# A change to a kernel

A Trainium2 kernel in raw Bass. Each change is traced through the code before it is run; then its result is given, and at the end why.

## The inputs

The reference program's inputs, by name, type and shape:

~~~text
x: float32 [16, 256, 256]
cond_1024: float32 [16, 256]
L0_cond_weight_matrix: float32 [512, 256]
L0_cond_W_proj: float32 [256, 256]
L0_cond_b_proj: float32 [256]
L0_ffn_w_gate: float32 [768, 256]
L0_ffn_w_up: float32 [768, 256]
L0_ffn_w_down: float32 [256, 768]
L1_cond_W_z: float32 [256, 256]
L1_cond_U_z: float32 [256, 256]
L1_cond_C_z: float32 [256, 256]
L1_cond_b_z: float32 [256]
L1_cond_W_r: float32 [256, 256]
L1_cond_U_r: float32 [256, 256]
L1_cond_C_r: float32 [256, 256]
L1_cond_b_r: float32 [256]
L1_cond_W: float32 [256, 256]
L1_cond_U: float32 [256, 256]
L1_cond_C: float32 [256, 256]
L1_cond_b: float32 [256]
L1_ffn_gate_w: float32 [256, 8]
L1_ffn_c_fc: float32 [8, 256, 1024]
L1_ffn_fc_bias: float32 [8, 1, 1024]
L1_ffn_c_proj: float32 [8, 1024, 256]
L1_ffn_proj_bias: float32 [8, 1, 256]
~~~

## The kernel

This version passes the check below. Parts that the changes do not touch are left out, as marked.

~~~python
from contextlib import ExitStack
import numpy as np
import concourse.bass as bass
from concourse import mybir
F32 = mybir.dt.float32
F16 = mybir.dt.float16
I16 = mybir.dt.int16
U16 = mybir.dt.uint16
U32 = mybir.dt.uint32
ALU = mybir.AluOpType
ACT = mybir.ActivationFunctionType
X = mybir.AxisListType.X
P = 128
BATCH, STEPS, D = 16, 256, 256
N = BATCH * STEPS
K = D // P
F = 768
FO = F // P
BLK = 512
NB = N // BLK
# ... lines 21 to 23 left out
E, TOPK = 8, 2
H = 4 * D
HM = H // P
CAP = int(1.25 * N * TOPK / E)
CT = CAP // P
SLOT_TILES = E * CT
QMAX = 32767.0
TINY = 1e-12
SC = 256.0
# ... lines 33 to 36 left out
C_ID, C_BLESS, C_BSAME, C_TLESS, C_IOTA, C_EIDX, C_EOFF, C_TILE, C_P1, C_DUM, C_END = np.cumsum(
# ... lines 38 to 53 left out
class Chain:
    def __init__(self, eng, sem, base=0):
        self.eng, self.sem, self.base, self.n = eng, sem, base, 0
    def link(self, ins):
        ins.then_inc(self.sem, 1)
        self.n += 1
    def wait(self):
        self.eng.wait_ge(self.sem, self.base + self.n)
# ... lines 62 to 64 left out
class Space:
    def __init__(self, nc, ctx, tag):
        self.nc, self.ctx, self.tag = nc, ctx, tag
    def sb(self, name, shape, dt):
        return self.ctx.enter_context(self.nc.sbuf_tensor(f"{self.tag}_{name}", shape, dt))
    def ps(self, name, shape, dt=F32):
        return self.ctx.enter_context(self.nc.psum_tensor(f"{self.tag}_ps_{name}", shape, dt))
    def sem(self, name):
        return self.ctx.enter_context(self.nc.semaphore(f"{self.tag}_{name}"))
def pair_products(wh, wl, xh, xl):
    return ((wh, xh), (wl, xh), (wh, xl))
def stage_logits(nc, a, keep):
    x0h, x0l, wTh, wTl, scal, cst = keep["x0h"], keep["x0l"], keep["wTh"], keep["wTl"], keep["scal"], keep["cst"]
    with ExitStack() as ctx:
# ... lines 79 to 85 left out
        xin = s.sb("xin", [P, 2, K, BLK], F32)
# ... lines 87 to 96 left out
        d_small, d_w = s.sem("d_small"), s.sem("d_w")
        d_x = [s.sem(f"d_x{i}") for i in range(2)]
        u_mm, u_done, v_mm, v_done = s.sem("u_mm"), s.sem("u_done"), s.sem("v_mm"), s.sem("v_done")
        L_mm, L_read, dq, w_deq = s.sem("L_mm"), s.sem("L_read"), s.sem("dq"), s.sem("w_deq")
        w_tr, w_hi, w_lo = s.sem("w_tr"), s.sem("w_hi"), s.sem("w_lo")
        mx_own, mx_all, sc_own, sc_done = s.sem("mx_own"), s.sem("mx_all"), s.sem("sc_own"), s.sem("sc_done")
        q_done, hi_done, lo_done, pad = s.sem("q_done"), s.sem("hi_done"), s.sem("lo_done"), s.sem("pad")
        NG = WCOLS // BLK
        def source(n):
            if n < 2 * K * FO:
                mat, k, o = n // (K * FO), n % (K * FO) // FO, n % FO
# ... lines 108 to 110 left out
        with nc.Block() as block:
            @block.sync
            def _(sp):
                sp.dma_start(cst[:], a["consts"]).then_inc(d_small, 16)
# ... lines 115 to 118 left out
                xT = a["xT"].rearrange("(k p) n -> p k n", p=P)
                with sp.Fori(0, NB // 2) as i:
                    for par in range(2):
                        sp.wait_ge(L_mm, 2 * i + par + 1)
                        sp.dma_start(xin[:, par], xT[:, :, bass.ds((2 * i + par) * BLK, BLK)]).then_inc(d_x[par], 16)
            @block.scalar
            def _(act):
# ... lines 126 to 136 left out
                act.activation(vT[:], ps_set[:, K * BATCH:2 * K * BATCH], ACT.Copy).then_inc(v_done, 1)
                for g in range(NG):
                    act.wait_ge(w_tr, g + 1)
                    act.activation(wTh[:, g * BLK:(g + 1) * BLK], ps_w[g % 2][:], ACT.Copy).then_inc(w_hi, 1)
                with act.Fori(0, NB) as j:
                    act.wait_ge(q_done, j + 1)
                    act.activation(x0h[:, :, bass.ds(j * BLK, BLK)], q[:],
                                   ACT.Copy).then_inc(hi_done, 1)
            @block.tensor
            def _(pe):
# ... lines 147 to 159 left out
                pe.sem_inc(L_mm, 2)
                with pe.Fori(0, NB // 2) as i2:
                    for par in range(2):
                        pe.wait_ge(d_x[par], 16 * i2 + 16)
                        pe.wait_ge(L_read, 2 * i2 + par + 1)
# ... lines 165 to 170 left out
                for g in range(NG):
                    if g >= 2:
                        pe.wait_ge(w_lo, g - 1)
                    for n in range(4):
                        c0 = source(4 * g + n)
                        i = pe.transpose(ps_w[g % 2][:, n * P:(n + 1) * P], wraw[:, c0:c0 + P], cst[:, C_ID:C_ID + P])
                    i.then_inc(w_tr, 1)
            @block.gpsimd
            def _(pool):
                pool.memset(x0h[:, :, N:N + P], 0.0).then_inc(pad, 1)
                pool.memset(x0l[:, :, N:N + P], 0.0).then_inc(pad, 1)
                pool.wait_ge(mx_own, 1)
                pool.partition_all_reduce(allmax[:, 1:2], allmax[:, 0:1], P, bass.bass_isa.ReduceOp.max).then_inc(mx_all, 1)
                pool.wait_ge(pad, 2)
            @block.vector
            def _(dve):
                c = Chain(dve, dq)
                dve.sem_inc(L_read, 2)
# ... lines 189 to 191 left out
                wide = [P, WCOLS // QBLOCK, QBLOCK]
                c.step(dve.tensor_reduce(wscale[:, 0], w3, X, ALU.max, apply_absolute_value=True))
                c.step(dve.tensor_scalar(wscale[:, 1], wscale[:, 0], 1.0 / 7.0, TINY, ALU.mult, ALU.max))
                c.step(dve.reciprocal(wscale[:, 2], wscale[:, 1]))
                c.step(dve.tensor_scalar(wscale[:, 3], wscale[:, 1], SC, None, ALU.mult))
                c.step(dve.tensor_tensor(w3, w3, wscale[:, 2].unsqueeze(2).to_broadcast(wide), ALU.mult))
                c.step(dve.tensor_scalar(wint[:], wraw[:], 7.0, -8.0, ALU.min, ALU.max))
                dve.tensor_tensor(w3, i3, wscale[:, 3].unsqueeze(2).to_broadcast(wide), ALU.mult).then_inc(w_deq, 1)
                dve.wait_ge(v_done, 1)
                with dve.Fori(0, NB // 2) as i2:
                    for par in range(2):
                        j = 2 * i2 + par
                        dve.wait_ge(L_mm, j + 3)
                        for m in range(K):
                            out = L[:, m, bass.ds(j * BLK, BLK)].rearrange("p (t b) -> p t b", b=BATCH)
                            o = dve.tensor_tensor(out, ps_L[par][m][:].rearrange("p (t b) -> p t b", b=BATCH),
                                                  vT[:, m].unsqueeze(1).to_broadcast([P, BLK // BATCH, BATCH]), ALU.add)
                        o.then_inc(L_read, 1)
                        dve.wait_ge(L_read, j + 3)
                        dve.tensor_reduce(blkmax[:, bass.ds(j, 1)], L[:, :, bass.ds(j * BLK, BLK)], mybir.AxisListType.XY, ALU.max,
                                          apply_absolute_value=True).then_inc(sc_own, 1)
                for g in range(NG):
                    dve.wait_ge(w_hi, g + 1)
                    dve.tensor_tensor(wTl[:, g * BLK:(g + 1) * BLK], ps_w[g % 2][:], wTh[:, g * BLK:(g + 1) * BLK],
                                      ALU.subtract).then_inc(w_lo, 1)
                dve.wait_ge(sc_own, NB)
                dve.tensor_reduce(allmax[:, 0:1], blkmax[:], X, ALU.max).then_inc(mx_own, 1)
                dve.wait_ge(mx_all, 1)
                c = Chain(dve, sc_done)
                c.step(dve.tensor_scalar(scal[:, S_X:S_X + 1], allmax[:, 1:2], 1.0 / QMAX, TINY, ALU.mult, ALU.max))
                c.step(dve.reciprocal(scal[:, S_TMP:S_TMP + 1], scal[:, S_X:S_X + 1]))
                dve.sem_inc(lo_done, 1)
                with dve.Fori(0, NB) as j:
                    dve.wait_ge(lo_done, j + 1)
                    dve.tensor_scalar(q[:], L[:, :, bass.ds(j * BLK, BLK)], scal[:, S_TMP:S_TMP + 1], QMAX, ALU.mult,
                                      ALU.min).then_inc(q_done, 1)
                    dve.wait_ge(hi_done, j + 1)
                    dve.tensor_tensor(x0l[:, :, bass.ds(j * BLK, BLK)], q[:], x0h[:, :, bass.ds(j * BLK, BLK)],
                                      ALU.subtract).then_inc(lo_done, 1)
(S_X, S_TMP, S_PU, S_PG, S_UP, S_GATE, S_CUP, S_CGATE, S_G2, S_C2, S_O, S_CO, S_XU, S_ALLU, S_ALLG, S_US2, S_DN, S_R, S_G65,
 S_MXA, S_MXB, S_END) = range(22)
def column(scal, n):
    return scal[:, n:n + 1]
def stage_gate_up(nc, a, keep):
    x0h, x0l, wTh, wTl, scal = keep["x0h"], keep["x0l"], keep["wTh"], keep["wTl"], keep["scal"]
    qup, R = keep["qup"], keep["R"]
    RING = 6
    with ExitStack() as ctx:
        s = Space(nc, ctx, "gu")
        unitmax = s.sb("unitmax", [P, 2, NB, FO], F32)
        rmax = s.sb("rmax", [P, NB * FO], F32)
# ... lines 243 to 273 stand in the diff
                pool.partition_all_reduce(scal[:, S_ALLU:S_ALLG + 1], scal[:, S_PU:S_PG + 1], P,
                                          bass.bass_isa.ReduceOp.max).then_inc(all_max, 1)
                pool.wait_ge(r_all, 1)
                pool.partition_all_reduce(column(scal, S_MXB), column(scal, S_MXA), P,
# ... lines 278 to 309 stand in the diff
                c.step(dve.tensor_scalar(column(scal, S_XU), column(scal, S_X), 1.0 / SC, None, ALU.mult))
                c.step(dve.tensor_scalar(scal[:, S_UP:S_GATE + 1], scal[:, S_ALLU:S_ALLG + 1], column(scal, S_XU), 1.0 / QMAX,
                                         ALU.mult, ALU.mult))
                c.step(dve.tensor_scalar(scal[:, S_UP:S_GATE + 1], scal[:, S_UP:S_GATE + 1], TINY, None, ALU.max))
# ... lines 314 to 330 stand in the diff
                c.step(dve.tensor_scalar(column(scal, S_G2), column(scal, S_MXB), column(scal, S_G65), 1.0 / QMAX, ALU.mult, ALU.mult))
                c.step(dve.tensor_scalar(column(scal, S_G2), column(scal, S_G2), TINY, None, ALU.max))
                c.step(dve.reciprocal(column(scal, S_R), column(scal, S_G2)))
                c.step(dve.tensor_tensor(column(scal, S_C2), column(scal, S_R), column(scal, S_G65), ALU.mult))
                c.step(dve.tensor_tensor(column(scal, S_US2), column(scal, S_G2), column(scal, S_UP), ALU.mult))
def stage_product(nc, a, keep):
    scal, qup, R = keep["scal"], keep["qup"], keep["R"]
    PIECE = 1536
    NP = FO * N // PIECE
    with ExitStack() as ctx:
        s = Space(nc, ctx, "pr")
        q2 = [s.sb(f"q2{i}", [P, PIECE], I16) for i in range(2)]
        pmax = s.sb("pmax", [P, NP], F32)
        q2_done, p_done, pm, all_own, all_max, v_sc = (s.sem(n) for n in ("q2_done", "p_done", "pm", "all_own", "all_max", "v_sc"))
        Rf = R[:].rearrange("p o n -> p (o n)")
        uf = qup[:].rearrange("p o n -> p (o n)")
        with nc.Block() as block:
            @block.scalar
            def _(act):
                with act.Fori(0, NP // 2) as i:
                    for par in range(2):
                        n = 2 * i + par
                        act.wait_ge(p_done, n + 1)
                        act.activation(q2[par][:], Rf[:, bass.ds(n * PIECE, PIECE)], ACT.Copy,
                                       scale=column(scal, S_C2)).then_inc(q2_done, 1)
            @block.gpsimd
            def _(pool):
                pool.wait_ge(all_own, 1)
                pool.partition_all_reduce(column(scal, S_MXB), column(scal, S_MXA), P,
                                          bass.bass_isa.ReduceOp.max).then_inc(all_max, 1)
            @block.vector
            def _(dve):
                dve.sem_inc(p_done, 2)
                with dve.Fori(0, NP // 2) as i:
                    for par in range(2):
                        n = 2 * i + par
                        cols = bass.ds(n * PIECE, PIECE)
                        dve.wait_ge(q2_done, n + 1)
                        dve.tensor_tensor(Rf[:, cols], q2[par][:], uf[:, cols], ALU.mult).then_inc(p_done, 1)
                        dve.wait_ge(p_done, n + 3)
                        dve.tensor_reduce(pmax[:, bass.ds(n, 1)], Rf[:, cols], X, ALU.max, apply_absolute_value=True).then_inc(pm, 1)
                dve.wait_ge(pm, NP)
                dve.tensor_reduce(column(scal, S_MXA), pmax[:], X, ALU.max).then_inc(all_own, 1)
                dve.wait_ge(all_max, 1)
                c = Chain(dve, v_sc)
                c.step(dve.tensor_scalar(column(scal, S_O), column(scal, S_MXB), column(scal, S_US2), 1.0 / QMAX, ALU.mult, ALU.mult))
                c.step(dve.tensor_scalar(column(scal, S_O), column(scal, S_O), TINY, None, ALU.max))
                c.step(dve.reciprocal(column(scal, S_R), column(scal, S_O)))
                c.step(dve.tensor_tensor(column(scal, S_CO), column(scal, S_R), column(scal, S_US2), ALU.mult))
                c.step(dve.tensor_scalar(column(scal, S_DN), column(scal, S_O), 1.0 / SC, None, ALU.mult))
def stage_down(nc, a, keep):
    x1h, x1l, wTh, wTl, scal, R, cst = (keep[n] for n in ("x0h", "x0l", "wTh", "wTl", "scal", "R", "cst"))
    D0 = 2 * K * F
# ... lines 384 to 476 stand in the diff
    table = keep["table"]
    G = 3
    R_, Z_, C_ = range(G)
    NC2 = NT // 2
    with ExitStack() as ctx:
        s = Space(nc, ctx, "gru")
        condT = s.sb("condT", [P, K, BATCH], F32)
        raw = s.sb("raw", [P, 2, G, K, D], F32)
        cond_w = s.sb("cond_w", [P, G, K, D], F32)
        bias = s.sb("bias", [P, G * K], F32)
        gwraw = s.sb("gwraw", [P, K, E], F32)
        wh, wl = s.sb("wh", [P, 2, G, K, D], F16), s.sb("wl", [P, 2, G, K, D], F16)
        gwh, gwl = s.sb("gwh", [P, K, E], F16), s.sb("gwl", [P, K, E], F16)
        idh, idsc = s.sb("idh", [P, P], F16), s.sb("idsc", [P, P], F16)
        vf = s.sb("vf", [P, G * K, BATCH], F32)
        vh, vl = s.sb("vh", [P, G * K, BATCH], F16), s.sb("vl", [P, G * K, BATCH], F16)
        xc = [s.sb(f"xc{p}", [P, 2, K, P], F16) for p in range(2)]
        hh = [s.sb(f"hh{p}", [P, K, P], F16) for p in range(2)]
        hl = [s.sb(f"hl{p}", [P, K, P], F16) for p in range(2)]
        Hf = s.sb("Hf", [P, K, BATCH], F32)
        r, z, th, rv, zc, av, mv = (s.sb(n, [P, K, BATCH], F32) for n in ("r", "z", "th", "rv", "zc", "av", "mv"))
        rhh, rhl = s.sb("rhh", [P, K, BATCH], F16), s.sb("rhl", [P, K, BATCH], F16)
        rows = [s.sb(f"rows{p}", [P, 2 * D], F16) for p in range(2)]
        psg = [[s.ps(f"g{g}{p}", [P, BLK]) for p in range(2)] for g in range(G)]
        ps_t = s.ps("t", [P, 2 * BLK], F16)
        ps_l = s.ps("l", [P, BLK])
        d_in, d_tab, rows_free = s.sem("d_in"), s.sem("d_tab"), s.sem("rows_free")
        v_mm, setup, xc_ready, proj_done = s.sem("v_mm"), s.sem("setup"), s.sem("xc_ready"), s.sem("proj_done")
        r_mm, z_mm, c_mm, r_done, z_done, t_done = (s.sem(n) for n in ("r_mm", "z_mm", "c_mm", "r_done", "z_done", "t_done"))
        rh_hi, rh_lo, h_hi, h_lo, dv = (s.sem(n) for n in ("rh_hi", "rh_lo", "h_hi", "h_lo", "dv"))
        tile_mm, lg_read, row_done, init = s.sem("tile_mm"), s.sem("lg_read"), s.sem("row_done"), s.sem("init")
        def cols(step):
            return slice(step * BATCH, (step + 1) * BATCH)
        with nc.Block() as block:
            @block.sync
            def _(sp):
                sp.dma_start(condT[:], a["condT"].rearrange("(k p) b -> p k b", p=P)).then_inc(d_in, 16)
                sp.dma_start(bias[:], a["b_gru"]).then_inc(d_in, 16)
                sp.dma_start(gwraw[:], a["gate_w"].rearrange("(k p) e -> p k e", p=P)).then_inc(d_in, 16)
                for g in range(G):
                    sp.dma_start(cond_w[:, g], a["C_gru"][g].rearrange("(k p) n -> p k n", p=P)).then_inc(d_in, 16)
                    sp.dma_start(raw[:, 0, g], a["U_gru"][g].rearrange("(k p) n -> p k n", p=P)).then_inc(d_in, 16)
                    sp.dma_start(raw[:, 1, g], a["W_gru"][g].rearrange("(k p) n -> p k n", p=P)).then_inc(d_in, 16)
                sp.sem_inc(rows_free, 2)
                with sp.Fori(0, NC2) as i:
                    for par in range(2):
                        c = 2 * i + par
                        sp.wait_ge(row_done, c + 2)
                        sp.dma_start(table[bass.ds(c * P, P), 0:2 * D], rows[par][:].bitcast(U16)).then_inc(d_tab, 16)
                        sp.wait_ge(d_tab, 16 * c + 16)
                        sp.sem_inc(rows_free, 1)
                sp.wait_ge(row_done, NT + 2)
                sp.dma_start(table[NT * P:(NT + 1) * P, 0:2 * D], rows[0][:].bitcast(U16)).then_inc(d_tab, 16)
                sp.wait_ge(d_tab, 16 * (NT + 1))
            @block.gpsimd
            def _(pool):
                def fetch(c, par):
                    pool.tensor_copy(xc[par][:, 0], x1h[:, :, bass.ds(c * P, P)])
                    pool.tensor_copy(xc[par][:, 1], x1l[:, :, bass.ds(c * P, P)]).then_inc(xc_ready, 1)
                fetch(0, 0)
                with pool.Fori(0, NC2) as i:
# ... lines 538 to 542 left out
            def _(pe):
                def share_of_x(par, lo, hi):
                    n = 0
                    for g in range(G):
                        for m in range(K):
                            out = psg[g][par][:, m * P:(m + 1) * P]
                            ms = slice(m * P, (m + 1) * P)
                            todo = [(w, x) for k in range(K) for w, x in
                                    pair_products(wh[:, 1, g, k, ms], wl[:, 1, g, k, ms], xc[par][:, 0, k], xc[par][:, 1, k])]
                            for v in (vh, vl):
                                todo.append((idsc[:], v[:, g * K + m].unsqueeze(1).to_broadcast([P, TILE_STEPS, BATCH])))
                            for j, (w, x) in enumerate(todo):
                                if lo <= n < hi:
                                    o = out.rearrange("p (t b) -> p t b", b=BATCH) if j >= 3 * K else out
                                    ins = pe.matmul(o, w, x, start=(m == 0 and j == 0), stop=True, skip_group_check=True)
                                n += 1
                    if hi == n:
                        ins.then_inc(proj_done, 1)
                def recurrence(g, par, step, high, low, low_ready):
# ... lines 562 to 569 left out
                    for m in range(K):
                        for k in range(K):
                            ins = pe.matmul(outs[m], wh[:, 0, g, k, m * P:(m + 1) * P], low(k), start=False, stop=True,
                                            skip_group_check=True)
                    return ins
                def finished_tile(par):
# ... lines 576 to 579 left out
                    for k in range(K):
                        for h, w in ((hh, gwh), (hl, gwh), (hh, gwl)):
                            ins = pe.matmul(ps_l[:, 0:E], h[par][:, k], w[:, k], start=(n == 0), stop=(n == 3 * K - 1))
                            n += 1
                    ins.then_inc(tile_mm, 1)
                pe.wait_ge(d_in, 192)
                for g in range(G):
                    for m in range(K):
                        for k in range(K):
                            c0 = (g * K + m) * BATCH
                            ins = pe.matmul(ps_l[:, c0:c0 + BATCH], cond_w[:, g, k, m * P:(m + 1) * P], condT[:, k],
                                            start=(k == 0), stop=(k == K - 1))
                ins.then_inc(v_mm, 1)
                pe.wait_ge(setup, 1)
                pe.sem_inc(proj_done, 1)
# ... lines 595 to 624 left out
            def _(act):
# ... lines 626 to 629 left out
                act.sem_inc(row_done, 1)
                with act.Fori(0, NC2) as i:
                    for par in range(2):
                        c = 2 * i + par
                        for st in range(TILE_STEPS):
                            t = TILE_STEPS * c + st
                            act.wait_ge(r_mm, t + 1)
                            act.activation(r[:], gate(R_, par, st), ACT.Sigmoid, scale=INV2).then_inc(r_done, 1)
                            act.wait_ge(z_mm, t + 1)
                            act.activation(z[:], gate(Z_, par, st), ACT.Sigmoid, scale=INV2).then_inc(z_done, 1)
# ... lines 640 to 647 left out
                            act.activation(th[:], gate(C_, par, st), ACT.Tanh, scale=INV2).then_inc(t_done, 1)
# ... lines 649 to 654 left out
            def _(dve):
# ... lines 656 to 674 left out
                dve.tensor_tensor(vl[:], vf[:], vh[:], ALU.subtract).then_inc(setup, 1)
                dve.sem_inc(h_hi, 1)
                dve.sem_inc(h_lo, 1)
                dve.sem_inc(lg_read, 1)
                def logits(c):
                    dve.wait_ge(tile_mm, c + 1)
                    dve.tensor_scalar(Lg[:, bass.ds(c, 1)], ps_l[:, 0:E].unsqueeze(1), INV2, None, ALU.mult).then_inc(lg_read, 1)
                with dve.Fori(0, NC2) as i:
                    for par in range(2):
                        c = 2 * i + par
                        for st in range(TILE_STEPS):
# ... lines 686 to 690 left out
                            dve.tensor_tensor(rhl[:], rv[:], rhh[:], ALU.subtract).then_inc(rh_lo, 1)
                            dve.wait_ge(z_done, t + 1)
                            dve.tensor_scalar(zc[:], z[:], -1.0, 1.0, ALU.mult, ALU.add).then_inc(dv, 1)
# ... lines 694 to 701 left out
                            dve.tensor_tensor(hh[par][:, :, cols(st)], mv[:], av[:], ALU.add).then_inc(h_hi, 1)
                            dve.tensor_tensor(Hf[:], mv[:], av[:], ALU.add).then_inc(dv, 1)
# ... lines 704 to 708 left out
def stage_route(nc, a, keep):
    cst, Lg, table, gidx, sidx = keep["cst"], keep["Lg"], keep["table"], keep["gidx"], keep["sidx"]
# ... lines 711 to 713 left out
    with ExitStack() as ctx:
# ... lines 715 to 735 left out
        ch, exp_in, exp_done, prob_ready, d_prob = (s.sem(n) for n in ("ch", "exp_in", "exp_done", "prob_ready", "d_prob"))
        count_in, ranked, ones_ready, ones_used = (s.sem(n) for n in ("count_in", "ranked", "ones_ready", "ones_used"))
# ... lines 738 to 740 left out
        with nc.Block() as block:
            @block.sync
            def _(sp):
                sp.wait_ge(prob_ready, 1)
                sp.dma_start(table[P:, 2 * D:].rearrange("(i p) c -> p i c", p=P), prob2[:].bitcast(U16)).then_inc(d_prob, 16)
# ... lines 746 to 751 left out
            def _(pe):
# ... lines 753 to 762 left out
                for b in range(NQ // QB):
                    pe.wait_ge(ones_ready, b + 1)
                    for q in range(QB):
                        ins = pe.matmul(ps_i[:, 0:2 * SLOT_TILES], onelo[b % 2][:, q], val[b % 2][:, q].rearrange("p a n -> p (a n)"),
                                        start=(b == 0 and q == 0), stop=(b == NQ // QB - 1 and q == QB - 1))
                    ins.then_inc(ones_used, 1)
            @block.vector
            def _(dve):
# ... lines 771 to 787 left out
                dve.tensor_tensor(pr[:, 0], best[:, 1], best[:, 0], ALU.subtract).then_inc(exp_in, 1)
# ... lines 789 to 798 left out
                dve.sem_inc(count_in, 1)
# ... lines 800 to 805 left out
                dve.tensor_tensor(prob2[:], prob[:], eq[:], ALU.add).then_inc(prob_ready, 1)
# ... lines 807 to 820 left out
                for b in range(NQ // QB):
# ... lines 822 to 833 left out
                    dve.sem_inc(ones_ready, 1)
# ... lines 835 to 842 left out
def stage_experts(nc, a, keep):
    table, gidx, sidx, cst, out = keep["table"], keep["gidx"], keep["sidx"], keep["cst"], a["out"]
    GROUPS = [(0, 4), (4, 4), (8, CT - 8)]
    RFC, RG, RY = 4, 3, 4
    UNITS = len(GROUPS) * HM
    with ExitStack() as ctx:
# ... lines 849 to 869 left out
        d_b, d_w, d_s = s.sem("d_b"), s.sem("d_w"), s.sem("d_s")
        d_g = [s.sem(f"d_g{p}") for p in range(2)]
        idx_in, w_hi, w_lo, xt_mm, xt_done = (s.sem(n) for n in ("idx_in", "w_hi", "w_lo", "xt_mm", "xt_done"))
        fc_mm, gel_done, g_hi, g_lo, y_mm, y1_done, y_done, idr, stored, fb_in, w_in = (
            s.sem(n) for n in ("fc_mm", "gel_done", "g_hi", "g_lo", "y_mm", "y1_done", "y_done", "idr", "stored", "fb_in", "w_in"))
        def order(T, fc, proj):
            T(0), T(1), fc(0), T(2), fc(1), proj(0), fc(2), proj(1), proj(2)
        with nc.Block() as block:
            @block.sync
            def _(sp):
                sp.dma_start(fcb[:], a["fc_bias"]).then_inc(d_b, 16)
                sp.dma_start(pjb[:], a["proj_bias"].partition_broadcast(P)).then_inc(d_b, 16)
                with sp.Fori(0, E + 1) as e:
                    sp.wait_ge(w_lo, 2 * e + 1)
                    sp.dma_start(wst[0][:], a["c_fc"][bass.ds(e % E, 1)].squeeze(0).rearrange("(k p) n -> p k n", p=P)).then_inc(d_w, 16)
                    sp.dma_start(wst[1][:], a["c_proj"][bass.ds(e % E, 1)].squeeze(0).rearrange("(k p) n -> p k n", p=P)).then_inc(d_w, 16)
            @block.gpsimd
            def _(pool):
                def gathers(e, p):
                    n = e % E * CT
                    pool.tensor_copy(gi[p][:], gidx[:, bass.ds(n, CT)]).then_inc(idx_in, 1)
                    pool.tensor_copy(si[p][:], sidx[:, bass.ds(n, CT)]).then_inc(idx_in, 1)
                    pool.wait_ge(idx_in, 2 * e + 2)
                    pool.tensor_copy(fb[p][:], fcb[:, bass.ds(e % E * HM, HM)]).then_inc(fb_in, 1)
# ... lines 894 to 897 left out
                def scatters(e, p):
                    for t in range(CT):
                        n = e * CT + t
                        pool.wait_ge(y_done, n + 3)
                        pool.sem_inc(stored, 1)
                        pool.indirect_dma_start(out=out, out_offset=bass.IndirectOffsetOnAxis(ap=si[p][:, t:t + 1], axis=0),
                                                in_=y[(p * CT + t) % RY][:], in_offset=None, compute_op=ALU.add).then_inc(d_s, 16)
                        pool.wait_ge(d_s, 16 * n + 16)
                def weights(e, visit, p):
                    pool.wait_ge(d_g[p], 16 * CT * visit)
                    pool.tensor_copy(weight[p][:], got[p][:, :, 2 * D:].bitcast(F32)[:, :, bass.ds(e % E, 1)]).then_inc(w_in, 1)
                pool.wait_ge(d_b, 32)
                pool.sem_inc(stored, RY - 1)
# ... lines 911 to 919 left out
            def _(pe):
                pe.sem_inc(y_mm, CT + 1)
                pe.wait_ge(idr, 1)
                with pe.Fori(0, E // 2) as i:
                    for p in range(2):
                        e = 2 * i + p
                        def T(g):
# ... lines 927 to 929 left out
                            for t in range(t0, t0 + nt):
                                pe.wait_ge(xt_done, CT * e + t + 1)
                                for j in range(2 * K):
                                    ins = pe.transpose(ps_x[t % 2][:, j * P:(j + 1) * P], got[p][:, t, j * P:(j + 1) * P].bitcast(F16), idh[:])
                                ins.then_inc(xt_mm, 1)
                        def fc(g):
# ... lines 936 to 939 left out
                            cols = slice(t0 * P, (t0 + nt) * P)
                            for m in range(HM):
                                u = g * HM + m
                                pe.wait_ge(gel_done, UNITS * e + u + 1)
                                ms, n = slice(m * P, (m + 1) * P), 0
                                for k in range(K):
                                    for w, x in pair_products(wh[p][0][:, k, ms], wl[p][0][:, k, ms], xg[:, 0, k, cols], xg[:, 1, k, cols]):
                                        ins = pe.matmul(ps_f[u % RFC][:, 0:nt * P], w, x, start=(n == 0), stop=(n == 3 * K - 1))
                                        n += 1
                                ins.then_inc(fc_mm, 1)
                        def proj(g):
                            t0, nt = GROUPS[g]
                            gb = (p + g) % 2
                            pe.wait_ge(g_lo, UNITS * e + (g + 1) * HM + RG)
                            for t in range(t0, t0 + nt):
                                pe.wait_ge(y1_done, CT * e + t + 1)
                                cs, n = slice((t - t0) * P, (t - t0 + 1) * P), 0
                                for k in range(HM):
                                    for x, w in ((Gh, wh), (Gl, wh), (Gh, wl)):
                                        ins = pe.matmul(ps_y[t % 2][:, 0:D], x[gb][:, k, cs], w[p][1][:, k], start=(n == 0),
                                                        stop=(n == 3 * HM - 1))
                                        n += 1
                                ins.then_inc(y_mm, 1)
                        order(T, fc, proj)
            @block.scalar
            def _(act):
                def split_high(e, p):
                    act.wait_ge(d_w, 32 * e + 32)
                    act.wait_ge(y_mm, CT * e + 1)
                    for j in range(2):
                        act.activation(wh[p][j][:], wst[j][:], ACT.Copy, scale=SC).then_inc(w_hi, 1)
                act.sem_inc(gel_done, RFC)
                act.sem_inc(y_done, 2)
                act.wait_ge(d_b, 32)
                split_high(0, 0)
                with act.Fori(0, E // 2) as i:
                    for p in range(2):
                        e = 2 * i + p
                        def fc(g):
# ... lines 979 to 981 left out
                            for m in range(HM):
                                u = g * HM + m
                                act.wait_ge(fc_mm, UNITS * e + u + 1)
                                act.wait_ge(g_lo, UNITS * e + u + 1)
# ... lines 986 to 989 left out
                        def proj(g):
# ... lines 991 to 993 left out
                            for t in range(t0, t0 + nt):
                                act.wait_ge(y1_done, CT * e + t + 3)
                                act.wait_ge(stored, CT * e + t + 1)
                                act.activation(y[(p * CT + t) % RY][:], y1[t % 2][:], ACT.Copy,
                                               scale=weight[p][:, t]).then_inc(y_done, 1)
                        order(lambda g: None, fc, proj)
            @block.vector
            def _(dve):
                def split_low(e, p):
                    for j in range(2):
                        dve.wait_ge(w_hi, 2 * e + j + 1)
                        flat = [x[:].rearrange("p a b -> p (a b)") for x in (wl[p][j], wst[j], wh[p][j])]
                        dve.scalar_tensor_tensor(out=flat[0], in0=flat[1], scalar=SC, in1=flat[2], op0=ALU.mult,
                                                 op1=ALU.subtract).then_inc(w_lo, 1)
# ... lines 1008 to 1044 left out
def adaln_ffn_moe_kernel(nc, a, stages=99):
    with ExitStack() as ctx:
        s = s0 = Space(nc, ctx, "all")
        keep = {
            "cst": s.sb("cst", [P, C_END], F32),
            "scal": s.sb("scal", [P, S_END], F32),
            "x0h": s.sb("x0h", [P, K, N + P], F16),
            "x0l": s.sb("x0l", [P, K, N + P], F16),
# ... lines 1053 to 1055 left out
            keep["wTh"] = s.sb("wTh", [P, WCOLS], F16)
            keep["wTl"] = s.sb("wTl", [P, WCOLS], F16)
            stage_logits(nc, a, keep)
            keep["R"] = s.sb("R", [P, FO, N], F32)
            with ExitStack() as inner2:
                keep["qup"] = Space(nc, inner2, "ffn").sb("qup", [P, FO, N], I16)
# ... lines 1062 to 1064 left out
        if stages > 4:
            keep["Lg"] = s0.sb("Lg", [P, NT + 1, E], F32)
            keep["gidx"], keep["sidx"] = (s0.sb(n, [P, SLOT_TILES], U32) for n in ("gidx", "sidx"))
            keep["table"] = nc.dram_tensor("state_rows", (P * (NT + 1), ROW), U16, kind="Internal").ap()
# ... lines 1069 to 1073 left out
def laid_out(v):
    c = np.ascontiguousarray
    cols = lambda b: c(b.reshape(-1, P).T)
# ... lines 1077 to 1109 left out
~~~

## The check

Each version is built for the chip and then run in the instruction-level simulator with its race detector on. The run must end, and the outputs must be finite and agree with the reference within bounds. A version can fail by a data race, a semaphore race, a deadlock, NaN or inf, wrong values, a read of memory that it has not written, or a refusal by the build. The simulator fills memory that was never written with NaN and refuses most reads of bytes that still belong to an earlier tile. The race detector takes semaphore waits and drains, with what follows from them, as order. Queue order serves between TensorE's matmuls and transposes, except in the row-tile case below; on another engine it does not order a compute instruction's write after an earlier compute instruction's read, whatever the distance. It also counts as data races, when nothing orders them, two engines on one PSUM bank and 32-partition quadrant, reads included; two matmuls from different row tiles of one tiling mode into one bank and quadrant; and two Pool instructions in which different Q7 cores both read or both write the same 16 partitions, the cores being counted from each operand's start partition. A wait on an engine's compute instruction covers its earlier compute instructions. Most reads of SBUF or PSUM bytes last written under another tensor's name are refused, padding included.

## Change 1, to the kernel above

~~~diff
--- before.py
+++ after.py
@@ -243,31 +243,35 @@
         gq = [s.sb(f"gq{i}", [P, BLK], I16) for i in range(2)]
         sg = [s.sb(f"sg{i}", [P, BLK], F32) for i in range(2)]
         sq = [s.sb(f"sq{i}", [P, BLK], U16) for i in range(2)]
-        ps = [s.ps(f"ps{i}", [P, BLK]) for i in range(RING)]
-        mm0, rd0, mm1, rd1 = s.sem("mm0"), s.sem("rd0"), s.sem("mm1"), s.sem("rd1")
-        own_max, all_max, v_sc, sc_ready = s.sem("own_max"), s.sem("all_max"), s.sem("v_sc"), s.sem("sc_ready")
-        sig_done, R_done, rm, sq_done = s.sem("sig_done"), s.sem("R_done"), s.sem("rm"), s.sem("sq_done")
-        gq_done, up_done, r_all, init = s.sem("gq_done"), s.sem("up_done"), s.sem("r_all"), s.sem("init")
-        UNITS = 2 * FO
-        def products(pe, mm, rd):
-            with pe.Fori(0, NB) as j:
-                for u in range(UNITS):
-                    pe.wait_ge(rd, UNITS * j + u + 1)
-                    mat, o = divmod(u, FO)
-                    i = 0
-                    for k in range(K):
-                        w0 = (mat * K + k) * F + o * P
-                        cols = bass.ds(j * BLK, BLK)
-                        for w, xx in pair_products(wTh[:, w0:w0 + P], wTl[:, w0:w0 + P], x0h[:, k, cols], x0l[:, k, cols]):
-                            ins = pe.matmul(ps[u % RING][:], w, xx, start=(i == 0), stop=(i == 3 * K - 1))
-                            i += 1
-                    ins.then_inc(mm, 1)
+        ps = [s.ps(f"p{i}", [P, BLK]) for i in range(RING)]
+        mm0, rd_up, rd_gate, mm1, rd1 = s.sem("mm0"), s.sem("rd_up"), s.sem("rd_gate"), s.sem("mm1"), s.sem("rd1")
+        upmax, own_max, all_max = s.sem("upmax"), s.sem("own_max"), s.sem("all_max")
+        v_sc, sc_ready, sig_done, R_done, rm, sq_done, r_all, up_int = (
+            s.sem(n) for n in ("v_sc", "sc_ready", "sig_done", "R_done", "rm", "sq_done", "r_all", "up_int"))
+        def unit(pe, j, mat, o, bank, done):
+            n = 0
+            cols = bass.ds(j * BLK, BLK)
+            for k in range(K):
+                w0 = (mat * K + k) * F + o * P
+                for w, x in pair_products(wTh[:, w0:w0 + P], wTl[:, w0:w0 + P], x0h[:, k, cols], x0l[:, k, cols]):
+                    ins = pe.matmul(ps[bank][:], w, x, start=(n == 0), stop=(n == 3 * K - 1))
+                    n += 1
+            ins.then_inc(done, 1)
         with nc.Block() as block:
             @block.tensor
             def _(pe):
-                products(pe, mm0, rd0)
-                pe.wait_ge(rd0, RING + NB * UNITS)
-                products(pe, mm1, rd1)
+                with pe.Fori(0, NB) as j:
+                    for o in range(FO):
+                        pe.wait_ge(rd_up, FO * j + o + 1)
+                        unit(pe, j, 0, o, 2 * o % RING, mm0)
+                        pe.wait_ge(rd_gate, FO * j + o + 1)
+                        unit(pe, j, 1, o, (2 * o + 1) % RING, mm0)
+                pe.wait_ge(rd_up, NB * FO + RING // 2)
+                pe.wait_ge(rd_gate, NB * FO + RING // 2)
+                with pe.Fori(0, NB) as j:
+                    for o in range(FO):
+                        pe.wait_ge(rd1, FO * j + o + 1)
+                        unit(pe, j, 1, o, o, mm1)
             @block.gpsimd
             def _(pool):
                 pool.wait_ge(own_max, 1)
@@ -278,32 +282,37 @@
                                           bass.bass_isa.ReduceOp.max).then_inc(all_max, 1)
             @block.scalar
             def _(act):
+                act.sem_inc(rd_up, RING // 2)
                 act.sem_inc(rd1, RING)
+                with act.Fori(0, NB) as j:
+                    for o in range(FO):
+                        act.wait_ge(mm0, 2 * (FO * j + o) + 1)
+                        act.activation(R[:, o, bass.ds(j * BLK, BLK)], ps[2 * o % RING][:], ACT.Copy).then_inc(rd_up, 1)
                 act.wait_ge(sc_ready, 1)
                 with act.Fori(0, NB) as j:
-                    for u in range(UNITS):
-                        act.wait_ge(mm1, UNITS * j + u + 1)
-                        mat, o = divmod(u, FO)
-                        if mat == 0:
-                            act.activation(qup[:, o, bass.ds(j * BLK, BLK)], ps[u % RING][:], ACT.Copy,
-                                           scale=column(scal, S_CUP)).then_inc(rd1, 1)
-                        else:
-                            g = u % 2
-                            act.wait_ge(R_done, FO * j + o + 1)
-                            act.activation(gq[g][:], ps[u % RING][:], ACT.Copy, scale=column(scal, S_CGATE)).then_inc(rd1, 1)
-                            act.wait_ge(rd1, UNITS * j + u + RING + 1)
-                            act.activation(sg[g][:], gq[g][:], ACT.Sigmoid, scale=column(scal, S_GATE)).then_inc(sig_done, 1)
+                    cols = bass.ds(j * BLK, BLK)
+                    act.activation(qup[:, 0:FO // 2, cols], R[:, 0:FO // 2, cols], ACT.Copy, scale=column(scal, S_CUP)).then_inc(up_int, 1)
+                    for o in range(FO):
+                        g = o % 2
+                        act.wait_ge(mm1, FO * j + o + 1)
+                        act.wait_ge(R_done, FO * j + o + 1)
+                        act.activation(gq[g][:], ps[o][:], ACT.Copy, scale=column(scal, S_CGATE)).then_inc(rd1, 1)
+                        act.wait_ge(rd1, FO * j + o + RING + 1)
+                        act.activation(sg[g][:], gq[g][:], ACT.Sigmoid, scale=column(scal, S_GATE)).then_inc(sig_done, 1)
             @block.vector
             def _(dve):
-                dve.sem_inc(rd0, RING)
+                dve.sem_inc(rd_gate, RING // 2)
                 dve.sem_inc(R_done, 2)
                 with dve.Fori(0, NB) as j:
-                    for u in range(UNITS):
-                        mat, o = divmod(u, FO)
-                        dve.wait_ge(mm0, UNITS * j + u + 1)
-                        dve.tensor_reduce(unitmax[:, mat, bass.ds(j, 1), o:o + 1], ps[u % RING][:], X, ALU.max,
-                                          apply_absolute_value=True).then_inc(rd0, 1)
-                dve.wait_ge(rd0, RING + NB * UNITS)
+                    for o in range(FO):
+                        dve.wait_ge(rd_up, FO * j + o + 1 + RING // 2)
+                        dve.tensor_reduce(unitmax[:, 0, bass.ds(j, 1), o:o + 1], R[:, o, bass.ds(j * BLK, BLK)], X, ALU.max,
+                                          apply_absolute_value=True).then_inc(upmax, 1)
+                        dve.wait_ge(mm0, 2 * (FO * j + o) + 2)
+                        dve.tensor_reduce(unitmax[:, 1, bass.ds(j, 1), o:o + 1], ps[(2 * o + 1) % RING][:], X, ALU.max,
+                                          apply_absolute_value=True).then_inc(rd_gate, 1)
+                dve.wait_ge(upmax, NB * FO)
+                dve.wait_ge(rd_gate, RING // 2 + NB * FO)
                 dve.tensor_reduce(scal[:, S_PU:S_PG + 1], unitmax[:], mybir.AxisListType.XY, ALU.max).then_inc(own_max, 1)
                 dve.wait_ge(all_max, 1)
                 c = Chain(dve, v_sc)
@@ -314,17 +323,21 @@
                 c.step(dve.reciprocal(scal[:, S_CUP:S_CGATE + 1], scal[:, S_UP:S_GATE + 1]))
                 c.step(dve.tensor_scalar(scal[:, S_CUP:S_CGATE + 1], scal[:, S_CUP:S_CGATE + 1], column(scal, S_XU), None, ALU.mult))
                 dve.tensor_scalar(column(scal, S_G65), column(scal, S_GATE), 1.0 / 65536.0, None, ALU.mult).then_inc(sc_ready, 1)
+                dve.wait_ge(sc_ready, 1)
                 with dve.Fori(0, NB) as j:
+                    cols = bass.ds(j * BLK, BLK)
+                    dve.tensor_scalar(qup[:, FO // 2:FO, cols], R[:, FO // 2:FO, cols], column(scal, S_CUP), QMAX, ALU.mult, ALU.min)
                     for o in range(FO):
                         g = o % 2
                         n = FO * j + o
                         dve.wait_ge(sig_done, n + 1)
                         dve.tensor_scalar(sq[g][:], sg[g][:], 65536.0, 65535.0, ALU.mult, ALU.min).then_inc(sq_done, 1)
+                        if o == 0:
+                            dve.wait_ge(up_int, j + 1)
                         dve.wait_ge(sq_done, n + 1)
-                        dve.tensor_tensor(R[:, o, bass.ds(j * BLK, BLK)], gq[g][:], sq[g][:], ALU.mult).then_inc(R_done, 1)
+                        dve.tensor_tensor(R[:, o, cols], gq[g][:], sq[g][:], ALU.mult).then_inc(R_done, 1)
                         dve.wait_ge(R_done, n + 3)
-                        dve.tensor_reduce(rmax[:, bass.ds(n, 1)], R[:, o, bass.ds(j * BLK, BLK)], X, ALU.max,
-                                          apply_absolute_value=True).then_inc(rm, 1)
+                        dve.tensor_reduce(rmax[:, bass.ds(n, 1)], R[:, o, cols], X, ALU.max, apply_absolute_value=True).then_inc(rm, 1)
                 dve.wait_ge(rm, NB * FO)
                 dve.tensor_reduce(column(scal, S_MXA), rmax[:], X, ALU.max).then_inc(r_all, 1)
                 dve.wait_ge(all_max, 2)
@@ -384,93 +397,120 @@
     with ExitStack() as ctx:
         s = Space(nc, ctx, "dn")
         xin = [s.sb(f"xin{i}", [P, K, BLK], F32) for i in range(2)]
-        qo, qh, ql = s.sb("qo", [P, FO, BLK], I16), s.sb("qh", [P, FO, BLK], F16), s.sb("ql", [P, FO, BLK], F16)
+        qo = s.sb("qo", [P, FO, BLK], I16)
+        qh = [s.sb(f"qh{i}", [P, FO, BLK], F16) for i in range(2)]
+        ql = [s.sb(f"ql{i}", [P, FO, BLK], F16) for i in range(2)]
         x1 = [s.sb(f"x1{i}", [P, K, BLK], F32) for i in range(2)]
         rows = s.sb("rows", [P, 4, D], F32)
-        ps_d = [[s.ps(f"ps_d{p}{m}", [P, BLK]) for m in range(K)] for p in range(2)]
-        ps_t = [s.ps(f"ps_t{i}", [P, 2, D]) for i in range(2)]
+        ps_d = [[s.ps(f"d{p}{m}", [P, BLK]) for m in range(K)] for p in range(2)]
+        ps_t = [s.ps(f"t{i}", [P, 2, D]) for i in range(2)]
         d_x = [s.sem(f"d_x{i}") for i in range(2)]
-        d_out = s.sem("d_out")
+        d_out, stored = s.sem("d_out"), s.sem("stored")
         qo_done, qh_done, ql_done, mm, x1_done, hi_done, lo_done, tr, rows_done = (
             s.sem(n) for n in ("qo_done", "qh_done", "ql_done", "mm", "x1_done", "hi_done", "lo_done", "tr", "rows_done"))
+        def blocks(eng, one):
+            one(0, 0)
+            with eng.Fori(0, (NB - 4) // 2) as i:
+                one(2 * i + 1, 1)
+                one(2 * i + 2, 0)
+            for j in range(NB - 3, NB):
+                one(j, j % 2)
+        def before(j, n):
+            return not isinstance(j, int) or j + n < NB
         with nc.Block() as block:
             @block.sync
             def _(sp):
                 xT = a["xT"].rearrange("(k p) n -> p k n", p=P)
+                sp.sem_inc(stored, 1)
                 sp.dma_start(a["out"][N:N + DUMMY, :], cst[:, 0:D]).then_inc(d_out, 16)
-                with sp.Fori(0, NB // 2) as i:
-                    for par in range(2):
-                        j = 2 * i + par
+                sp.wait_ge(d_out, 16)
+                for par in range(2):
+                    sp.dma_start(xin[par][:], xT[:, :, par * BLK:(par + 1) * BLK]).then_inc(d_x[par], 16)
+                def one(j, par):
+                    sp.wait_ge(rows_done, j + 2)
+                    sp.dma_start(a["out"][bass.ds(j * BLK, BLK), :].rearrange("(c p) n -> p c n", p=P), rows[:]).then_inc(d_out, 16)
+                    if before(j, 2):
                         sp.wait_ge(x1_done, j + 1)
-                        sp.dma_start(xin[par][:], xT[:, :, bass.ds(j * BLK, BLK)]).then_inc(d_x[par], 16)
-                sp.wait_ge(d_out, 16 * (NB + 1))
+                        sp.dma_start(xin[par][:], xT[:, :, bass.ds((j + 2) * BLK, BLK)]).then_inc(d_x[par], 16)
+                    sp.wait_ge(d_out, 16 * j + 32)
+                    sp.sem_inc(stored, 1)
+                blocks(sp, one)
             @block.scalar
             def _(act):
                 def integers(j):
                     act.wait_ge(ql_done, j + 1)
                     act.activation(qo[:], R[:, :, bass.ds(j * BLK, BLK)], ACT.Copy, scale=column(scal, S_CO)).then_inc(qo_done, 1)
+                def rows_out(j):
+                    act.wait_ge(tr, j + 2)
+                    act.wait_ge(stored, j + 1)
+                    for h in range(2):
+                        r = act.activation(rows[:, 2 * h:2 * h + 2], ps_t[h][:], ACT.Copy)
+                    r.then_inc(rows_done, 1)
+                def one(j, par):
+                    if before(j, 2):
+                        integers(j + 2)
+                    act.wait_ge(x1_done, j + 1)
+                    act.activation(x1h[:, :, bass.ds(j * BLK, BLK)], x1[par][:], ACT.Copy, scale=SC).then_inc(hi_done, 1)
+                    if not isinstance(j, int) or j > 0:
+                        rows_out(j - 1)
                 act.sem_inc(rows_done, 1)
-                with act.Fori(0, NB // 2) as i:
-                    for par in range(2):
-                        j = 2 * i + par
-                        integers(j)
-                        act.wait_ge(x1_done, j + 3)
-                        act.activation(x1h[:, :, bass.ds(j * BLK, BLK)], x1[par][:], ACT.Copy, scale=SC).then_inc(hi_done, 1)
-                        act.wait_ge(tr, j + 2)
-                        act.wait_ge(d_out, 16 * j + 16)
-                        for h in range(2):
-                            r = act.activation(rows[:, 2 * h:2 * h + 2], ps_t[h][:], ACT.Copy)
-                        r.then_inc(rows_done, 1)
-                        act.wait_ge(rows_done, j + 2)
-                        act.dma_start(a["out"][bass.ds(j * BLK, BLK), :].rearrange("(c p) n -> p c n", p=P), rows[:])\
-                           .then_inc(d_out, 16)
+                integers(0)
+                integers(1)
+                blocks(act, one)
+                rows_out(NB - 1)
             @block.tensor
             def _(pe):
+                def rows_back(j, par):
+                    pe.wait_ge(x1_done, j + 1)
+                    pe.wait_ge(rows_done, j + 1)
+                    for c in range(4):
+                        for k in range(K):
+                            ins = pe.transpose(ps_t[c // 2][:, c % 2, k * P:(k + 1) * P], x1[par][:, k, c * P:(c + 1) * P],
+                                               cst[:, C_ID:C_ID + P])
+                    ins.then_inc(tr, 1)
+                def one(j, par):
+                    pe.wait_ge(ql_done, j + 2)
+                    for m in range(K):
+                        n = 0
+                        for k in range(FO):
+                            w0 = D0 + k * D + m * P
+                            for w, x in pair_products(wTh[:, w0:w0 + P], wTl[:, w0:w0 + P], qh[par][:, k], ql[par][:, k]):
+                                ins = pe.matmul(ps_d[par][m][:], w, x, start=(n == 0), stop=(n == 3 * FO - 1))
+                                n += 1
+                    ins.then_inc(mm, 1)
+                    if not isinstance(j, int) or j > 0:
+                        rows_back(j - 1, 1 - par)
                 pe.sem_inc(mm, 1)
                 pe.sem_inc(tr, 1)
-                with pe.Fori(0, NB // 2) as i2:
-                    for par in range(2):
-                        j = 2 * i2 + par
-                        pe.wait_ge(ql_done, j + 2)
-                        pe.wait_ge(x1_done, j + 1)
-                        for m in range(K):
-                            i = 0
-                            for k in range(FO):
-                                w0 = D0 + k * D + m * P
-                                for w, xx in pair_products(wTh[:, w0:w0 + P], wTl[:, w0:w0 + P], qh[:, k], ql[:, k]):
-                                    ins = pe.matmul(ps_d[par][m][:], w, xx, start=(i == 0), stop=(i == 3 * FO - 1))
-                                    i += 1
-                        ins.then_inc(mm, 1)
-                        pe.wait_ge(x1_done, j + 3)
-                        pe.wait_ge(rows_done, j + 1)
-                        for c in range(4):
-                            for k in range(K):
-                                ins = pe.transpose(ps_t[c // 2][:, c % 2, k * P:(k + 1) * P], x1[par][:, k, c * P:(c + 1) * P],
-                                                   cst[:, C_ID:C_ID + P])
-                        ins.then_inc(tr, 1)
+                blocks(pe, one)
+                rows_back(NB - 1, (NB - 1) % 2)
             @block.vector
             def _(dve):
-                dve.sem_inc(x1_done, 2)
+                def split(j, par):
+                    dve.wait_ge(qo_done, j + 1)
+                    if not isinstance(j, int) or j > 0:
+                        dve.wait_ge(mm, j)
+                    dve.tensor_copy(qh[par][:], qo[:]).then_inc(qh_done, 1)
+                    dve.wait_ge(qh_done, j + 1)
+                    dve.tensor_tensor(ql[par][:], qo[:], qh[par][:], ALU.subtract).then_inc(ql_done, 1)
+                def one(j, par):
+                    if before(j, 1):
+                        split(j + 1, 1 - par)
+                    dve.wait_ge(mm, j + 2)
+                    dve.wait_ge(d_x[par], 16 * (j // 2) + 16 if isinstance(j, int) else 8 * (j + 1 - par) + 8 + 8 * par)
+                    dve.wait_ge(tr, j if not isinstance(j, int) else max(j, 1))
+                    for m in range(K):
+                        o = dve.scalar_tensor_tensor(out=x1[par][:, m], in0=ps_d[par][m][:], scalar=column(scal, S_DN),
+                                                     in1=xin[par][:, m], op0=ALU.mult, op1=ALU.add)
+                    o.then_inc(x1_done, 1)
+                    dve.wait_ge(x1_done, j + 1)
+                    dve.wait_ge(hi_done, j + 1)
+                    dve.scalar_tensor_tensor(out=x1l[:, :, bass.ds(j * BLK, BLK)], in0=x1[par][:], scalar=SC,
+                                             in1=x1h[:, :, bass.ds(j * BLK, BLK)], op0=ALU.mult, op1=ALU.subtract)\
+                       .then_inc(lo_done, 1)
                 dve.sem_inc(ql_done, 1)
-                with dve.Fori(0, NB // 2) as i:
-                    for par in range(2):
-                        j = 2 * i + par
-                        dve.wait_ge(qo_done, j + 1)
-                        dve.wait_ge(mm, j + 1)
-                        dve.tensor_copy(qh[:], qo[:]).then_inc(qh_done, 1)
-                        dve.wait_ge(qh_done, j + 1)
-                        dve.tensor_tensor(ql[:], qo[:], qh[:], ALU.subtract).then_inc(ql_done, 1)
-                        dve.wait_ge(mm, j + 2)
-                        dve.wait_ge(d_x[par], 16 * i + 16)
-                        dve.wait_ge(tr, j + 1)
-                        for m in range(K):
-                            o = dve.scalar_tensor_tensor(out=x1[par][:, m], in0=ps_d[par][m][:], scalar=column(scal, S_DN),
-                                                         in1=xin[par][:, m], op0=ALU.mult, op1=ALU.add)
-                        o.then_inc(x1_done, 1)
-                        dve.wait_ge(hi_done, j + 1)
-                        dve.scalar_tensor_tensor(out=x1l[:, :, bass.ds(j * BLK, BLK)], in0=x1[par][:], scalar=SC,
-                                                 in1=x1h[:, :, bass.ds(j * BLK, BLK)], op0=ALU.mult, op1=ALU.subtract)\
-                           .then_inc(lo_done, 1)
+                split(0, 0)
+                blocks(dve, one)
                 dve.wait_ge(lo_done, NB)
 def stage_gru(nc, a, keep):
     x1h, x1l, cst, Lg = keep["x0h"], keep["x0l"], keep["cst"], keep["Lg"]
~~~

### Trace

Step 1. The diff in order.
- Gate/up PSUM: tensors renamed p0 to p5, with RING 6. Semaphores are now mm0, rd_up, rd_gate, mm1, rd1, upmax, own_max, all_max, v_sc, sc_ready, sig_done, R_done, rm, sq_done, r_all, up_int.
- PE: pass one alternates up (even banks) and gate (odd banks). Pass two does gate only, banks 0 to 5.
- Scalar: copies up PSUM to R, then R[:, 0:3] to qup, then gate, gq and sg.
- Vector: reduces R and the gate PSUM, scales R[:, 3:6] to qup, and gains an up_int wait.
- Down buffers: qh and ql doubled, psum renamed, `stored` added, helpers `blocks` and `before`.
- Down sync: all output stores move here, and xin is prefetched two blocks ahead.
- Down scalar, PE, vector: peeled loops, rows one block late, split one block early. The d_x wait gets a new formula, and the start value of x1_done goes away.

Step 2. Constants: N=4096, NB=8, K=2, FO=6. Gate/up banks in pass one: let n = 6j+o. Up uses bank 2o%6 = 0,2,4,0,2,4, a period of 3. PE waits rd_up >= n+1. With a start of 3, n=3 needs 4, which is read 0 finished. The gate side uses 1,3,5 with the same arithmetic on rd_gate. The last trip n=47 needs 48, and 3+45 means read 44 finished. Scalar reads only even banks and vector only odd ones, so no bank is shared by readers.

Step 3. Do readers see finished data? mm0 rises by one per unit: up n gives 2n+1 and gate n gives 2n+2, matching both waits. Vector reads R[:, o] after `rd_up >= n+4`, which is 3+(n+1), the scalar copy of n. R is thus written under its own name before its first read. Final waits are upmax 48 and rd_gate 51; both totals are reached.

Step 4. Pass two: PE waits for 51 on both semaphores, then uses bank o with rd1 starting at 6, so n=6 needs 7, read 0. Scalar reads its own R copies after sc_ready, which vector raises after having waited for rd_up 51. That orders them.

Step 5. Overwriting R: could vector's product for block j land while R is still being read? For o = 0 to 2 the reader is scalar, closed by `dve.wait_ge(up_int, j + 1)`. For o = 3 to 5 the reader is vector's own qup instruction, which has no increment. The sq instruction follows it, and `dve.wait_ge(sq_done, n + 1)` covers earlier vector instructions before the first R write.

Step 6. gq and sg slots: scalar waits R_done >= n+1 with a start of 2, so n=2 needs product 0. sq[g] is rewritten at n, after vector waited R_done n+1 in trip n-2. Pool's two reductions keep own_max, r_all and all_max. The I16 output of tensor_scalar has a column scalar and an immediate, both legal in SBUF. The vector half is clipped at 32767; the scalar half is scaled from the same maximum as before.

Step 7. Space in down. Growth is 2 x 6144 = 12288 bytes. Down: xin 8192, qo 6144, qh and ql 24576, x1 8192, rows 4096, so 51200. The passing gate/up stage holds qup 49152 plus unitmax 384, rmax 192, gq 2048, sg 4096, sq 2048, so 57920 beside the same x0h, x0l, wTh, wTl, R. The old down stage's 38912 with qup kept would give 33792+18432+98304+49152+38912 = 238592 bytes, above the roughly 208 KiB usable, so qup is gone by then. Down needs less than gate/up, and it fits. PSUM: 4 banks of ps_d and 2 of ps_t.

Step 8. `blocks` gives 0; then i=0: 1,2; i=1: 3,4; then 5,6,7. All eight blocks are visited with the right parity. Start of down by hand:
- Scalar integers(0): ql_done >= 1, met by the start value. Vector split(0) needs qo_done 1 and makes ql_done 2. Scalar integers(1) needs 2.
- Vector one(0): split(1) needs qo_done 2 and mm 1 (start 1), and makes ql_done 3. It then waits mm 2, which PE's block 0 gives after ql_done 2. It waits d_x[0] >= 16*0+16 = 16, given by the prefetch, and tr >= 1, the start value. x1_done becomes 1.
- Scalar one(0): integers(2) needs ql_done 3, then hi_done becomes 1.
- Vector writes x1l for block 0.

Step 9. Vector one(1), par=1, inside the Fori with i=0, so j = 2*i+1 is not an int. split(2) waits qo_done 3 and mm >= 1+1 = 2, met. Then mm >= 3 comes from PE block 1. The next wait is `8 * (j + 1 - par) + 8 + 8 * par` on d_x[1]. With j=1, par=1: 8*1 + 8 + 8 = 24. Is 24 intended? The int branch would give 16*(1//2)+16 = 16. For par=0, j=2 the formula gives 8*3+8 = 32, equal to 16*1+16. So the odd branch alone is 8 too high.

Step 10. Who can bring d_x[1] to 24? The prefetch of block 1 gives 16. The next load into xin[1] is block 3, issued in sync's one(1) after `sp.wait_ge(rows_done, j + 2)` = 3 and `sp.wait_ge(x1_done, j + 1)` = 2. x1_done 2 comes only from vector's block 1, which stands behind the wait for 24. rows_done 3 needs tr 3, whose transposes of block 1 wait for x1_done 2 as well. Sync's one(0) loads only block 2, into xin[0] on d_x[0]. No other line increments d_x[1]. The circle is closed: vector waits on sync, and sync waits on vector. It holds on every schedule.

Step 11. Remaining down hazards, briefly. qh[par] for split j+1 waits mm j+1, the matmuls of j-1. ps_d[par] is rewritten at j after rows_back(j-2) waited x1_done j-1. x1[par] is rewritten after tr >= j, the transposes of j-2, and hi_done was waited for. rows is guarded by `stored`. d_out has one transfer in flight at a time, 16j+32. No race shows before block 1.

Step 12. Weighing. Gate/up closes; its riskiest new access, vector overwriting R, is held by up_int and sq_done. In down, the wait for 24 on d_x[1] at block 1 cannot be met, since only 16 arrives before vector itself moves on. The forecast is that the run stops there in a deadlock.

Verdict before the run: it deadlocks (chance of passing: 3 in 100).

### Result

The version deadlocked.

~~~text
DeadlockException: Deadlock detected!
simulate(): machine quiescent with 5 timeline(s) still parked — deadlock:
  Core 0: SP waits for ACT, ACT waits for DVE, DVE waits for SP.
  The program has branches, so an instruction said to be still to come may never run.
  Core 0: SP is stuck at I-1219 (DMACopy, kernel.py:431): dn_rows_done (Sem157) is 1 and must be >= 2. ACT I-1340 (Activation, kernel.py:447) would add 1, but comes 4 instructions after I-6393, where ACT is stuck; 5 more instructions would add to it.
  Core 0: ACT is stuck at I-6393 (FusedRegOps, just before kernel.py:453): dn_x1_done (Sem153) is 1 and must be >= 2. DVE I-1738 (TensorScalarPtr, kernel.py:503) would add 1, but comes 2 instructions after I-1736, where DVE is stuck; 4 more instructions would add to it.
  Core 0: DVE is stuck at I-1736 (EventSemaphore, just before kernel.py:503): dn_d_x1 (Sem146) is 16 and must be >= 24. SP I-1250 (DMACopy, kernel.py:434) would add 16, but comes 10 instructions after I-1219, where SP is stuck; 1 more instruction would add to it.
  Core 0: PL is stuck at I-1827 (EventSemaphore, just before kernel.py:574): barrier_Pool_Activation_PE_DVE_SP_gather (Sem96) is 0 and must be >= 4. SP I-1824 (Drain, just before kernel.py:553) would add 1, but comes 30 instructions after I-1219, where SP is stuck; 15 more instructions would add to it.
  ... the rest is left out
~~~

## Trying a fix

Steps 9 and 10 found this. In the message `dn_d_x1` is 16 where DVE needs 24; the parked SP, ACT and PL waits follow. The term `8 * par` is the slip: odd blocks need 8j + 8. The even and `int` forms are right. The message is cut.

~~~diff
--- before.py
+++ after.py
@@ -498,5 +498,5 @@
                         split(j + 1, 1 - par)
                     dve.wait_ge(mm, j + 2)
-                    dve.wait_ge(d_x[par], 16 * (j // 2) + 16 if isinstance(j, int) else 8 * (j + 1 - par) + 8 + 8 * par)
+                    dve.wait_ge(d_x[par], 16 * (j // 2) + 16 if isinstance(j, int) else 8 * (j + 1 - par) + 8)
                     dve.wait_ge(tr, j if not isinstance(j, int) else max(j, 1))
                     for m in range(K):
~~~

The loop now waits for 16 and 32 on `d_x[1]` at blocks 1 and 3, and for 32 and 48 on `d_x[0]` at blocks 2 and 4. Those loads are issued before the waits need them, and the next load into each buffer stands behind `x1_done`. No space changes. The remaining risk is a race in the later blocks that the deadlock hid; the counts of `tr`, `mm`, `stored` and `rows_done` close by hand, so passing is likely. Chance of passing: 90 in 100.

The patched version passed the check.

The pass confirms the new wait count and shows no race or wrong value behind the deadlock in the down stage; the patched version was not run on a chip. The patch cures the fault: block 1 no longer waits for a load that stands behind it. It gives up no overlap and no part of the change, and no second place needs mending. "Those loads are issued before the waits need them" goes too far: vector may reach a wait first, but the load does not depend on it.

## Why change 1 failed

The rule that decides the case is in the code: a wait must not ask for an increment that stands behind that same wait. Before the change, block `2 * i + par` waited for `16 * i + 16`, so both parities of a trip shared one count that matched the loads issued so far. Peeling block 0 moved the even block of a trip one load ahead of the odd one. The Trainium skill's page on debugging hangs lists unsatisfiable semaphore waits as a cause, so a chip would likely hang too (not run).

The trace in hindsight. Steps 9 and 10 decided it, and both hold. Step 10 closed the circle through the waits of sync's `one(1)`; the message shows it one block tighter, with sync already parked in `one(0)`, because `rows_out(0)` follows scalar's own wait on `x1_done`. The load of block 2 was therefore not reached, though the circle is of the same kind. The failing run got through gate/up and vector's part of down's block 0 with no report, which agrees with steps 2 to 8; the rows of block 0 were never copied out or stored. Step 11's ordering of later down blocks is supported by the patched version, which differs from the failing one only in the wait count. Step 7's claim that `qup` is gone rested on inference, and the build had room.

To carry over. When a loop is peeled and its DMA wait count is rewritten in terms of a runtime block index and a parity, evaluate the formula for both parities on the first loop trip and compare it with the loads issued so far on that slot's semaphore.
